# A change to a kernel

A Trainium2 kernel in raw Bass. Each change is traced through the code before it is run; then its result is given, and at the end why.

## The inputs

The reference program's inputs, by name, type and shape:

~~~text
L0_attn_a_x: float32 [2, 512, 256]
L0_attn_a_block_values: float32 [128, 64, 64, 16]
L0_attn_a_cols: int32 [128]
L0_attn_a_rows: int32 [128]
L0_attn_b_Wq: float32 [2048, 256]
L0_attn_b_Wk: float32 [512, 256]
L0_attn_b_Wv: float32 [512, 256]
L0_attn_b_Wo: float32 [256, 2048]
L0_attn_b_q_scale: float32 [128]
L0_attn_b_k_scale: float32 [128]
L0_ffn_gate_w: float32 [16, 256]
L0_ffn_w13: float32 [16, 352, 256]
L0_ffn_w2: float32 [16, 256, 176]
L0_ffn_sw13: float32 [704, 256]
L0_ffn_sw2: float32 [256, 352]
~~~

## The kernel

This version passes the check below. Parts that the changes do not touch are left out, as marked.

~~~python
from contextlib import ExitStack
import concourse.bass as bass
from concourse import mybir
F32 = mybir.dt.float32
F32R = mybir.dt.float32r
BF16 = mybir.dt.bfloat16
I32 = mybir.dt.int32
ALU = mybir.AluOpType
ACT = mybir.ActivationFunctionType
AX_X = mybir.AxisListType.X
P = 128
B, C, D = 2, 512, 256
NT = B * C // P
GC = C // P
KH = D // P
NBLK, BS, KS = 128, 64, 16
NCB = C // BS
NST = KS // 2
HO = BS // 2
XPITCH = 272
NE, EI, TOPK = 16, 176, 6
# ... lines 22 to 26 left out
HALF = B * C // 2
NH, NKV, HD = 16, 4, 128
REP = NH // NKV
NU = B * REP
NQ = C // P
POFF = [P * (j * (j + 1) // 2) for j in range(NQ + 1)]
TOFF = [P * sum(NQ - i for i in range(k)) for k in range(NQ + 1)]
LN_EPS = 1e-5
QK_EPS = 1e-6
MASKED = -1e30
def layernorm_engines(tag, ctx, nc, cm, pm, ps):
    sb = lambda n, s, d: ctx.enter_context(nc.sbuf_tensor(f"{tag}_{n}", s, d))
    stats, moments = sb("stats", [P, NT, 6], F32), sb("moments", [P, NT, 2], F32)
    var_eps, rstd = sb("var_eps", [P, NT], F32), sb("rstd", [P, NT], F32)
    xn = sb("xn", [P, NT, D], F32)
    xt_hi, xt_lo = sb("xt_hi", [P, KH, B * C], F32R), sb("xt_lo", [P, KH, B * C], F32R)
# ... lines 43 to 79 stand in the diff
def conv_phase(nc, cm, pm, ps, ins, wconv):
    with ExitStack() as ctx:
        sb = lambda n, s, d: ctx.enter_context(nc.sbuf_tensor(f"cv_{n}", s, d))
        x_dup = sb("x_dup", [P, B, NCB, D], F32)
        xc_hi, xc_lo = sb("xc_hi", [P, NCB, B, XPITCH], F32R), sb("xc_lo", [P, NCB, B, XPITCH], F32R)
# ... lines 85 to 93 left out
        ones = sb("ones", [P, 1], F32)
        zeros = sb("zeros", [P, D * B], BF16)
        any_high = sb("any_high", [1, 1], I32)
        stats, moments = sb("stats", [P, B * NCB, 6], F32), sb("moments", [P, B * NCB, 2], F32)
        var_eps, rstd = sb("var_eps", [P, B * NCB], F32), sb("rstd", [P, B * NCB], F32)
# ... lines 99 to 104 left out
        X = pm["X"]
        block = ctx.enter_context(nc.Block())
        BANKS = 4
        OB = HO // BANKS
        @block.sync
# ... lines 110 to 117 stand in the diff
                    sp.dma_start(raw[h][:], wconv[bass.ds(i * 4 + h, 1)].rearrange("a n f -> (a n) f"))\
# ... lines 119 to 130 stand in the diff
                             ACT.Copy).then_inc(s["xc_hi_done"], 1)
# ... lines 132 to 149 left out
        def _(g):
            g.iota(pair_iota[:], pattern=[[1, NCB * NCB]], base=0, channel_multiplier=0).then_inc(s["iota_done"], 1)
            g.memset(ones[:], 1.0).then_inc(s["const_done"], 1)
            g.memset(zeros[:], 0.0).then_inc(s["const_done"], 1)
            g.memset(pm["minus_half"][:], -0.5).then_inc(s["const_done"], 1)
# ... lines 155 to 162 stand in the diff
                                pattern=[[-1, P]], channel_multiplier=1)
            g.affine_select(out=pm["causal"][:], in_=pm["causal"][:], compare_op=ALU.is_ge, fill=MASKED, base=0,
                            pattern=[[-1, P]], channel_multiplier=1)
            g.wait_ge(s["var_ready"], 1)
            g.tensor_tensor(rstd[:], var_eps[:], pm["minus_half"][:, 0:B * NCB], ALU.pow).then_inc(s["rstd_ready"], 1)
        @block.vector
        def _(v):
# ... lines 170 to 190 left out
            v.tensor_scalar(var_eps[:], moments[:, :, 1], LN_EPS, None, ALU.add).then_inc(s["var_ready"], 1)
# ... lines 192 to 196 left out
            def low_stage(st, slot):
                for q in range(2 * BANKS):
                    v.wait_ge(s["ws_hi_done"], st * 2 * BANKS + q + 1)
                    h, bk = divmod(q, BANKS)
                    o0 = h * HO + bk * OB
                    v.tensor_tensor(ws_lo[slot][:, :, o0:o0 + OB].rearrange("p c o -> p o c"),
                                    ps[bk][:].rearrange("p (o c) -> p o c", o=OB),
# ... lines 204 to 210 stand in the diff
                v.wait_ge(s["xc_hi_done"], n + 1)
                v.tensor_tensor(xc_lo[k * BS:(k + 1) * BS, :, b, lo:lo + D], x_dup[k * BS:(k + 1) * BS, b, :, :],
                                xc_hi[k * BS:(k + 1) * BS, :, b, lo:lo + D].bitcast(F32),
                                ALU.subtract).then_inc(s["xc_lo_done"], 1)
# ... lines 215 to 275 left out
def ffn_phase(nc, cm, pm, ps, ins, tag, out):
    with ExitStack() as ctx:
        sb = lambda n, s, d: ctx.enter_context(nc.sbuf_tensor(f"{tag}_{n}", s, d))
        xt_hi, xt_lo, xt_done, ln = layernorm_engines(tag, ctx, nc, cm, pm, ps)
        WC = KH * 2 * P
        wraw = [sb(f"wraw{i}", [P, WC + D], F32) for i in range(2)]
        w_hi = [sb(f"w_hi{i}", [P, WC + D], F32R) for i in range(2)]
        w_lo = [sb(f"w_lo{i}", [P, WC + D], F32R) for i in range(2)]
        gw, gw_hi, gw_lo = sb("gw", [P, KH * NE], F32), sb("gw_hi", [P, KH, NE], F32R), sb("gw_lo", [P, KH, NE], F32R)
# ... lines 285 to 290 left out
        lmax, lsh, lexp = sb("lmax", [P, NT], F32), sb("lsh", [P, NT, NE], F32), sb("lexp", [P, NT, NE], F32)
# ... lines 292 to 296 left out
        comb = sb("comb", [P, NT, P // NE, NE], F32)
        s = {n: cm(f"{tag}_{n}") for n in (
            "gw_in", "gw_hi_done", "gw_lo_done", "w13_hi_done", "w13_lo_done", "w2_hi_done", "w2_lo_done",
            "logits_ready", "gate_v", "exp_done", "comb_ready", "gate_t", "gate_rows_ready", "gu_ready", "act_done",
# ... lines 301 to 307 stand in the diff
            sp.dma_start(gw[:], ins["gate_w"]).then_inc(s["gw_in"], 16)
            def load(m, slot, w13, w2, rows):
                sp.dma_start(wraw[slot][:, 0:KH * 2 * rows], w13).then_inc(w_in[slot], 16)
                sp.dma_start(wraw[slot][0:rows, WC:WC + D], w2).then_inc(w_in[slot], 16)
# ... lines 312 to 333 left out
        @block.scalar
        def _(a):
            a.wait_ge(s["gw_in"], 16)
            a.activation(gw_hi[:].rearrange("p k e -> p (k e)"), gw[:], ACT.Copy).then_inc(s["gw_hi_done"], 1)
            ln["scalar"](a)
            a.wait_ge(s["gate_v"], 2)
            a.activation(lexp[:], lsh[:], ACT.Exp).then_inc(s["exp_done"], 1)
            def round_w13(m, slot, use, rows, reuse):
                a.wait_ge(w_in[slot], 32 * use)
                if reuse:
                    a.wait_ge(s["gu_ready"], 2 * m - 2)
                a.activation(w_hi[slot][:, 0:KH * 2 * rows], wraw[slot][:, 0:KH * 2 * rows], ACT.Copy)\
# ... lines 346 to 361 left out
            def tile(m, par, u0, next_use, rows, next_rows):
# ... lines 363 to 367 left out
                silu(2 * m + 1, 1, rows, not isinstance(m, int) or m >= 1)
                round_h(2 * m + 1, 1, u0 + 1, rows, not isinstance(m, int) or m >= 2)
            rows_of = list(SHARED) + [P] * NRT
            round_w13(0, 0, 1, rows_of[0], False)
            for m in range(NSH):
                tile(m, m % 2, 2 * (m % 2), (m + 1) // 2 + 1, rows_of[m], rows_of[m + 1])
            with a.Fori(0, NRT // 2 - 1) as i:
                for u in range(2):
# ... lines 376 to 378 left out
                tile(m, m % 2, 2 * (m % 2), (m + 1) // 2 + 1 if m + 1 < NTILE else None, P, P)
        @block.gpsimd
        def _(g):
            g.memset(prob[:], -1.0).then_inc(s["gate_t"], 1)
            ln["pool"](g)
            def low_w13(m, slot, rows):
                g.wait_ge(s["w13_hi_done"], m + 1)
                n = KH * 2 * rows
                g.tensor_tensor(w_lo[slot][:, 0:n], wraw[slot][:, 0:n], w_hi[slot][:, 0:n].bitcast(F32),
                                ALU.subtract).then_inc(s["w13_lo_done"], 1)
# ... lines 389 to 397 left out
            def tile(m, par, routed, has_next, rows, next_rows):
# ... lines 399 to 403 left out
                if routed:
                    scale(2 * m + 1, 1)
            rows_of = list(SHARED) + [P] * NRT
            low_w13(0, 0, rows_of[0])
            for m in range(NSH):
                tile(m, m % 2, False, True, rows_of[m], rows_of[m + 1])
            g.wait_ge(s["gate_rows_ready"], 2)
            with g.Fori(0, NRT // 2 - 1) as i:
# ... lines 412 to 416 left out
        def _(v):
# ... lines 418 to 495 left out
            for q in range(4):
                v.wait_ge(s["y_ready"], q + 1)
                dst = X[:, 2 * q:2 * q + 2, :].rearrange("p t d -> p (t d)")
                v.tensor_tensor(dst, dst, py[q][:], ALU.add).then_inc(s["x_added"], 1)
# ... lines 500 to 514 stand in the diff
                if reuse:
                    t.wait_ge(s["h_ready"], n - 1)
                (vhi, vlo), _ = weight_views(slot, rows)
                tok = slice(half * HALF, (half + 1) * HALF)
                for gu, bank in enumerate((pg, pu)):
                    steps = [(w[:, k, gu, :], x[:, k, tok]) for k in range(KH)
# ... lines 521 to 524 left out
            def down(n, half, m, slot, hslot, rows, first, last):
# ... lines 526 to 529 left out
                for j in range(4):
# ... lines 531 to 533 left out
                    for q, (h, w) in enumerate(trio):
                        mm = t.matmul(bank, h[hslot][0:rows, tok], w, start=first and q == 0 and j % 2 == 0,
                                      stop=last and q == 2, skip_group_check=True)
                    if last and j % 2:
                        mm.then_inc(s["y_ready"], 1)
# ... lines 539 to 545 stand in the diff
                    down(n - 2, n % 2, n // 2 - 1, (n // 2 - 1) % 2, (n - 2) % 4, SHARED[n // 2 - 1], n < 4, False)
# ... lines 547 to 561 left out
def attention_phase(nc, cm, pm, ps, ins):
    with ExitStack() as ctx:
        sb = lambda n, s, d: ctx.enter_context(nc.sbuf_tensor(f"at_{n}", s, d))
# ... lines 565 to 571 stand in the diff
        ones = sb("ones", [P, 1], F32)
        ksum, ksum_eps, krs = sb("ksum", [P, NT], F32), sb("ksum_eps", [P, NT], F32), sb("krs", [P, NT], F32)
        ksq = sb("ksq", [P, NT, HD], F32)
        kn = sb("kn", [P, NT, HD], F32)
        kt_hi, kt_lo = sb("kt_hi", [P, B, C], F32R), sb("kt_lo", [P, B, C], F32R)
        v_hi, v_lo = sb("v_hi", [P, NT, HD], F32R), sb("v_lo", [P, NT, HD], F32R)
        qt_hi, qt_lo = sb("qt_hi", [P, 2, C], F32R), sb("qt_lo", [P, 2, C], F32R)
        qsq = sb("qsq", [P, 2, C], F32)
        qsum, qrs = sb("qsum", [P, 2, NQ], F32), sb("qrs", [P, 2, NQ], F32)
        smax, sbias = sb("smax", [P, 2, NQ], F32), sb("sbias", [P, 2, NQ], F32)
        rsum, rrec = sb("rsum", [P, 2, NQ], F32), sb("rrec", [P, 2, NQ], F32)
        prob = sb("prob", [P, 2, POFF[NQ]], F32)
# ... lines 584 to 595 stand in the diff
        T_CUTS = (0, TOFF[1], TOFF[2], TOFF[4])
# ... lines 597 to 601 left out
        def _(sp):
# ... lines 603 to 605 left out
            sp.dma_start(oraw[:], ins["wo"][0]).then_inc(s["o_in"], 16)
            with sp.Fori(1, NKV) as g:
                sp.wait_ge(s["wq_lo_done"], g)
                sp.dma_start(wraw[:], ins["wqkv"][bass.ds(g, 1)].rearrange("a p f -> (a p) f")).then_inc(s["w_in"], 16)
                sp.wait_ge(s["wo_lo_done"], g)
# ... lines 611 to 623 stand in the diff
                        tt = 2 * q + j
                        a.activation(ksq[:, tt, :], kv[:, j, 0:HD], ACT.Square, accum_out=ksum[:, tt:tt + 1])\
                         .then_inc(s["ksum_done"], 1)
            def round_values(g):
# ... lines 628 to 642 stand in the diff
                        sl = score % 2
                        for j in reversed(range(NQ)):
                            if j % 2:
                                a.wait_ge(s["bias_done"], g * 2 * NU + (2 * score + (NQ - j + 1) // 2))
                            bank, col = S_BANK[j]
                            n = P * (j + 1)
# ... lines 649 to 716 stand in the diff
                 .then_inc(s["ksum_eps_done"], 1)
            def keys_and_values(g):
                v.wait_ge(s["krs_done"], g + 1)
                for tt in range(NT):
                    if tt % 2 == 0:
                        v.wait_ge(s["v_hi_done"], g * 4 + (tt // 2 + 1))
                    kv = ps[tt // 2][:].rearrange("p (t f) -> p t f", t=2)
                    v.tensor_scalar(kn[:, tt, :], kv[:, tt % 2, 0:HD], krs[:, tt:tt + 1], None, ALU.mult)\
                     .then_inc(s["kn_done"], 1)
                for q in range(4):
# ... lines 727 to 779 stand in the diff
                        for j in range(NQ):
# ... lines 781 to 810 stand in the diff
            v.wait_ge(s["acc_free"], 4 * NKV)
            group(NKV - 1, True)
        @block.tensor
        def _(t):
            ln["tensor"](t)
            t.wait_ge(xt_done, 4)
            t.wait_ge(s["ones_ready"], 1)
            def triple(dst, lhs, rhs, start, stop):
                (lh, ll), (rh, rl) = lhs, rhs
# ... lines 820 to 858 stand in the diff
                    for j in reversed(range(NQ)):
                        bank, col = S_BANK[j]
                        if u >= 1 and j >= 1:
                            done = NQ * (u - 1) + (NQ if j == 1 else NQ - j)
                            t.wait_ge(s["exp_done"], g * NU * NQ + done)
# ... lines 864 to 885 left out
                def values(u):
                    b, sl = u // REP, u % 2
                    if u >= 1:
                        t.wait_ge(s["ot_lo_done"], g * NU + u)
                    for i in range(NQ):
                        if i < 3:
                            t.wait_ge(s["pt_lo_done"], g * 3 * NU + (3 * u + i + 1))
                        src = slice(TOFF[i], TOFF[i + 1])
# ... lines 894 to 933 stand in the diff
                            m = triple(ps[Y_BANK + q][:, j * D:(j + 1) * D],
# ... lines 935 to 941 stand in the diff
def build(nc, ins, out):
    with ExitStack() as ctx:
        cm = lambda n: ctx.enter_context(nc.semaphore(n))
        sb = lambda n, s, d: ctx.enter_context(nc.sbuf_tensor(n, s, d))
        ps = [ctx.enter_context(nc.psum_tensor(f"bank{i}", [P, 512], F32)) for i in range(8)]
        pm = {
            "X": sb("X", [P, NT, D], F32),
            "ident": sb("ident", [P, P], F32),
            "ident_b": sb("ident_b", [P, P], BF16),
            "causal": sb("causal", [P, P], BF16),
            "minus_half": sb("minus_half", [P, B * NCB], F32),
# ... lines 953 to 987 left out
    arrays, ins = {}, {}
    for name, value in layouts.items():
        value = np.ascontiguousarray(value)
        arrays[f"in_{name}"] = value
        ins[name] = nc.dram_tensor(f"in_{name}", value.shape, mybir.dt.from_np(value.dtype), kind="ExternalInput").ap()
# ... lines 993 to 995 left out
~~~

## The check

Each version is built for the chip and then run in the instruction-level simulator with its race detector on. The run must end, and the outputs must be finite and agree with the reference within bounds. A version can fail by a data race, a semaphore race, a deadlock, NaN or inf, wrong values, a read of memory that it has not written, or a refusal by the build. The simulator fills memory that was never written with NaN and refuses most reads of bytes that still belong to an earlier tile.

## Change 1, to the kernel above

~~~diff
--- before.py
+++ after.py
@@ -43,37 +43,45 @@
     s = {n: cm(f"{tag}_{n}") for n in
          ("stats_done", "moments_done", "var_ready", "rstd_ready", "xn_ready", "xt_ready", "xt_hi_done", "xt_lo_done")}
     X = pm["X"]
+    HT = NT // 2
     def vector(v):
+        for half in range(2):
+            tiles = range(half * HT, half * HT + HT)
+            for t in tiles:
+                v.bn_stats(stats[:, t, :], X[:, t, :]).then_inc(s["stats_done"], 1)
+            for t in tiles:
+                v.wait_ge(s["stats_done"], t + 1)
+                v.bn_aggr(moments[:, t, :], stats[:, t, :]).then_inc(s["moments_done"], 1)
+            v.wait_ge(s["moments_done"], half * HT + HT)
+            v.tensor_scalar(var_eps[:, half * HT:half * HT + HT], moments[:, half * HT:half * HT + HT, 1], LN_EPS, None,
+                            ALU.add).then_inc(s["var_ready"], 1)
         for t in range(NT):
-            v.bn_stats(stats[:, t, :], X[:, t, :]).then_inc(s["stats_done"], 1)
-        for t in range(NT):
-            v.wait_ge(s["stats_done"], t + 1)
-            v.bn_aggr(moments[:, t, :], stats[:, t, :]).then_inc(s["moments_done"], 1)
-        v.wait_ge(s["moments_done"], NT)
-        v.tensor_scalar(var_eps[:], moments[:, :, 1], LN_EPS, None, ALU.add).then_inc(s["var_ready"], 1)
-        v.wait_ge(s["rstd_ready"], 1)
-        for t in range(NT):
+            if t % HT == 0:
+                v.wait_ge(s["rstd_ready"], t // HT + 1)
             v.tensor_scalar(xn[:, t, :], X[:, t, :], moments[:, t, 0:1], rstd[:, t:t + 1],
                             ALU.subtract, ALU.mult).then_inc(s["xn_ready"], 1)
         for b in range(KH * 2):
-            kh, half = b % KH, b // KH
+            half, kh = divmod(b, KH)
             v.wait_ge(s["xt_hi_done"], b + 1)
             dst = slice(half * HALF, half * HALF + HALF)
             v.tensor_tensor(xt_lo[:, kh, dst], ps[b][:], xt_hi[:, kh, dst].bitcast(F32),
                             ALU.subtract).then_inc(s["xt_lo_done"], 1)
     def pool(g):
-        g.wait_ge(s["var_ready"], 1)
-        g.tensor_tensor(rstd[:], var_eps[:], pm["minus_half"][:, 0:NT], ALU.pow).then_inc(s["rstd_ready"], 1)
+        for half in range(2):
+            part = slice(half * HT, half * HT + HT)
+            g.wait_ge(s["var_ready"], half + 1)
+            g.tensor_tensor(rstd[:, part], var_eps[:, part], pm["minus_half"][:, part], ALU.pow)\
+             .then_inc(s["rstd_ready"], 1)
     def tensor(t):
         for b in range(KH * 2):
-            kh, half = b % KH, b // KH
-            t.wait_ge(s["xn_ready"], 4 * half + 4)
-            for j in range(4):
-                m = t.transpose(ps[b][:, j * P:(j + 1) * P], xn[:, 4 * half + j, kh * P:(kh + 1) * P], pm["ident"][:])
+            half, kh = divmod(b, KH)
+            t.wait_ge(s["xn_ready"], HT * half + HT)
+            for j in range(HT):
+                m = t.transpose(ps[b][:, j * P:(j + 1) * P], xn[:, HT * half + j, kh * P:(kh + 1) * P], pm["ident"][:])
             m.then_inc(s["xt_ready"], 1)
     def scalar(a):
         for b in range(KH * 2):
-            kh, half = b % KH, b // KH
+            half, kh = divmod(b, KH)
             a.wait_ge(s["xt_ready"], b + 1)
             a.activation(xt_hi[:, kh, half * HALF:half * HALF + HALF], ps[b][:], ACT.Copy).then_inc(s["xt_hi_done"], 1)
     return xt_hi, xt_lo, s["xt_lo_done"], dict(vector=vector, pool=pool, tensor=tensor, scalar=scalar)
@@ -110,8 +118,13 @@
         def _(sp):
             sp.dma_start(colrow[:, 0:1], ins["cols"].rearrange("(n a) -> n a", a=1)).then_inc(s["cr_in"], 16)
             sp.dma_start(colrow[:, 1:2], ins["rows"].rearrange("(n a) -> n a", a=1)).then_inc(s["cr_in"], 16)
+            for b in range(B):
+                for k in range(2):
+                    sp.dma_start(x_dup[k * BS:(k + 1) * BS, b, :, :],
+                                 ins["x"][b].rearrange("(c i) t -> i c t", i=BS)).then_inc(s["xd_in"], 16)
             for h in range(4):
                 sp.dma_start(raw[h][:], wconv[h]).then_inc(raw_in[h], 16)
+            sp.dma_start(X[:], ins["x"].rearrange("b (g p) t -> p (b g) t", p=P)).then_inc(s["x_in"], 16)
             with sp.Fori(1, NST // 2) as i:
                 for h in range(4):
                     sp.wait_ge(s["summed"], i * 4 * BANKS + (h - 4 + 1) * BANKS)
@@ -119,12 +132,8 @@
                       .then_inc(raw_in[h], 16)
         @block.scalar
         def _(a):
-            for b in range(B):
-                for k in range(2):
-                    a.dma_start(x_dup[k * BS:(k + 1) * BS, b, :, :],
-                                ins["x"][b].rearrange("(c i) t -> i c t", i=BS)).then_inc(s["xd_in"], 16)
-            a.dma_start(X[:], ins["x"].rearrange("b (g p) t -> p (b g) t", p=P)).then_inc(s["x_in"], 16)
             def round_input(b, k):
+                a.wait_ge(s["pads_ready"], 2)
                 a.wait_ge(s["xn_ready"], NCB * (b + 1))
                 lo = KS - 1 - k
                 a.activation(xc_hi[k * BS:(k + 1) * BS, :, b, lo:lo + D], x_dup[k * BS:(k + 1) * BS, b, :, :],
@@ -155,8 +164,8 @@
             g.memset(pm["ident"][:], 0.0).then_inc(s["const_done"], 1)
             g.memset(pm["ident_b"][:], 0.0).then_inc(s["const_done"], 1)
             g.memset(pm["causal"][:], 0.0).then_inc(s["const_done"], 1)
-            g.memset(xc_hi[:].bitcast(F32), 0.0).then_inc(s["pads_ready"], 1)
-            g.memset(xc_lo[:].bitcast(F32), 0.0).then_inc(s["pads_ready"], 1)
+            for x in (xc_hi, xc_lo):
+                g.memset(x[:, :, :, 0:KS - 1].bitcast(F32), 0.0).then_inc(s["pads_ready"], 1)
             g.wait_ge(s["const_done"], 6)
             for m in (pm["ident"], pm["ident_b"]):
                 g.affine_select(out=m[:], in_=m[:], compare_op=ALU.not_equal, fill=1.0, base=0,
@@ -204,7 +213,6 @@
                                     ws_hi[slot][:, :, o0:o0 + OB].bitcast(F32).rearrange("p c o -> p o c"),
                                     ALU.subtract).then_inc(s["ws_lo_done"], 1)
             low_stage(0, 0)
-            v.wait_ge(s["pads_ready"], 2)
             for n in range(2 * B):
                 b, k = divmod(n, 2)
                 lo = KS - 1 - k
@@ -301,7 +309,7 @@
             "scaled_done", "h_ready", "h_hi_done", "h_lo_done", "down_done", "y_ready", "x_added", "out_done")}
         w_in = [cm(f"{tag}_w_in{i}") for i in range(2)]
         X = pm["X"]
-        pg, pu, py = ps[0:2], ps[2:4], ps[4:8]
+        pg, pu, py = ps[0:4:2], ps[1:4:2], ps[4:8]
         block = ctx.enter_context(nc.Block())
         @block.sync
         def _(sp):
@@ -500,15 +508,16 @@
         @block.tensor
         def _(t):
             ln["tensor"](t)
-            t.wait_ge(s["gw_lo_done"], 1)
-            t.wait_ge(xt_done, 4)
-            for tt in range(NT):
-                tok = slice(tt * P, (tt + 1) * P)
-                steps = [(x[:, k, tok], w[:, k, :]) for k in range(KH)
-                         for x, w in ((xt_hi, gw_hi), (xt_lo, gw_hi), (xt_hi, gw_lo))]
-                for q, (x, w) in enumerate(steps):
-                    m = t.matmul(py[3][:, tt * NE:(tt + 1) * NE], x, w, start=q == 0, stop=q == len(steps) - 1)
-            m.then_inc(s["logits_ready"], 1)
+            def gate_logits():
+                t.wait_ge(s["gw_lo_done"], 1)
+                t.wait_ge(xt_done, 2 * KH)
+                for tt in range(NT):
+                    tok = slice(tt * P, (tt + 1) * P)
+                    steps = [(x[:, k, tok], w[:, k, :]) for k in range(KH)
+                             for x, w in ((xt_hi, gw_hi), (xt_lo, gw_hi), (xt_hi, gw_lo))]
+                    for q, (x, w) in enumerate(steps):
+                        m = t.matmul(py[3][:, tt * NE:(tt + 1) * NE], x, w, start=q == 0, stop=q == len(steps) - 1)
+                m.then_inc(s["logits_ready"], 1)
             def gate_up(n, half, m, slot, rows, reuse):
                 if half == 0:
                     t.wait_ge(s["w13_lo_done"], m + 1)
@@ -539,7 +548,11 @@
                 if not last:
                     mm.then_inc(s["down_done"], 1)
             for n in range(2 * NSH):
+                if n < 2:
+                    t.wait_ge(xt_done, KH * (n + 1))
                 gate_up(n, n % 2, n // 2, (n // 2) % 2, SHARED[n // 2], n >= 2)
+                if n == 0:
+                    gate_logits()
                 if n == 1:
                     t.wait_ge(s["gate_v"], 2)
                 if n >= 2:
@@ -565,7 +578,8 @@
         xt_hi, xt_lo, xt_done, ln = layernorm_engines("at", ctx, nc, cm, pm, ps)
         GW = (REP + 2) * HD
         wraw = sb("wraw", [P, KH * GW], F32)
-        wq_hi, wq_lo = sb("wq_hi", [P, KH, GW], F32R), sb("wq_lo", [P, KH, GW], F32R)
+        wq_hi, wq_lo = sb("wq_hi", [P, KH, REP * HD], F32R), sb("wq_lo", [P, KH, REP * HD], F32R)
+        wkv_hi, wkv_lo = sb("wkv_hi", [P, KH, 2 * HD], F32R), sb("wkv_lo", [P, KH, 2 * HD], F32R)
         oraw = sb("oraw", [P, REP * D], F32)
         wo_hi, wo_lo = sb("wo_hi", [P, REP, D], F32R), sb("wo_lo", [P, REP, D], F32R)
         scales, kq_scale = sb("scales", [P, 2], F32), sb("kq_scale", [P, 1], F32)
@@ -584,12 +598,14 @@
         pt_hi, pt_lo = sb("pt_hi", [P, 2, TOFF[NQ]], F32R), sb("pt_lo", [P, 2, TOFF[NQ]], F32R)
         ot_hi, ot_lo = sb("ot_hi", [P, NU, C], F32R), sb("ot_lo", [P, NU, C], F32R)
         s = {n: cm(f"at_{n}") for n in (
-            "scale_in", "scale_ready", "ones_ready", "w_in", "o_in", "acc_free", "wq_hi_done", "wq_lo_done",
+            "scale_in", "scale_ready", "ones_ready", "w_in", "o_in", "acc_free", "wq_hi_done", "wq_lo_done", "wkv_hi_done", "wkv_lo_done",
             "wo_hi_done", "wo_lo_done", "kv_ready", "ksum_done", "ksum_eps_done", "krs_done", "kn_done", "kt_ready",
             "kt_hi_done", "kt_lo_done", "v_hi_done", "v_lo_done", "q_ready", "qsq_done", "qt_hi_done", "qt_lo_done",
             "qsum_ready", "qsum_done", "qrs_done", "s_ready", "max_done", "bias_done", "exp_done", "rec_done",
             "prob_done", "pt_ready", "pt_hi_done", "pt_lo_done", "o_ready", "ot_hi_done", "ot_lo_done", "y_ready")}
         X = pm["X"]
+        raw_q = wraw[:].rearrange("p (k f) -> p k f", k=KH)[:, :, 0:REP * HD]
+        raw_kv = wraw[:].rearrange("p (k f) -> p k f", k=KH)[:, :, REP * HD:GW]
         S_BANK = ((0, 0), (0, P), (1, 0), (2, 0))
         QSUM_COL = 3 * P
         Q_BANK, T_BANK, O_BANK, Y_BANK = 3, 4, 7, 4
@@ -611,13 +627,13 @@
                 sp.dma_start(oraw[:], ins["wo"][bass.ds(g, 1)].rearrange("a p f -> (a p) f")).then_inc(s["o_in"], 16)
         @block.scalar
         def _(a):
-            def round_weights(g, reuse):
+            def round_kv_weights(g):
                 a.wait_ge(s["w_in"], g * 16 + 16)
-                if reuse:
-                    a.wait_ge(s["q_ready"], g * NU)
-                a.activation(wq_hi[:].rearrange("p k f -> p (k f)"), wraw[:], ACT.Copy).then_inc(s["wq_hi_done"], 1)
-            def square_keys(g):
-                for q in range(4):
+                a.activation(wkv_hi[:], raw_kv, ACT.Copy).then_inc(s["wkv_hi_done"], 1)
+            def round_q_weights(g):
+                a.activation(wq_hi[:], raw_q, ACT.Copy).then_inc(s["wq_hi_done"], 1)
+            def square_keys(g, banks):
+                for q in banks:
                     a.wait_ge(s["kv_ready"], g * 4 + (q + 1))
                     kv = ps[q][:].rearrange("p (t f) -> p t f", t=2)
                     for j in range(2):
@@ -628,15 +644,19 @@
                 for q in range(4):
                     kv = ps[q][:].rearrange("p (t f) -> p t f", t=2)
                     a.activation(v_hi[:, 2 * q:2 * q + 2, :], kv[:, :, HD:2 * HD], ACT.Copy).then_inc(s["v_hi_done"], 1)
-            def group(g, last):
-                def query(u):
-                    a.wait_ge(s["q_ready"], g * NU + (u + 1))
-                    a.activation(qsq[:, u % 2, :], ps[Q_BANK][:], ACT.Square).then_inc(s["qsq_done"], 1)
-                    a.activation(qt_hi[:, u % 2, :], ps[Q_BANK][:], ACT.Copy).then_inc(s["qt_hi_done"], 1)
-                query(0)
+            def query(g, u):
+                a.wait_ge(s["q_ready"], g * NU + (u + 1))
+                a.activation(qsq[:, u % 2, :], ps[Q_BANK][:], ACT.Square).then_inc(s["qsq_done"], 1)
+                a.activation(qt_hi[:, u % 2, :], ps[Q_BANK][:], ACT.Copy).then_inc(s["qt_hi_done"], 1)
+            def open_group(g):
                 for b in range(B):
                     a.wait_ge(s["kt_ready"], g * B + (b + 1))
                     a.activation(kt_hi[:, b, :], ps[b][:], ACT.Copy, scale=kq_scale[:, 0:1]).then_inc(s["kt_hi_done"], 1)
+                query(g, 0)
+            def output(g, u):
+                a.wait_ge(s["o_ready"], g * NU + (u + 1))
+                a.activation(ot_hi[:, u, :], ps[O_BANK][:], ACT.Copy).then_inc(s["ot_hi_done"], 1)
+            def group(g, last):
                 for k in range(NU + 1):
                     score, turn, value, ahead = steps_of(k)
                     if score is not None:
@@ -649,68 +669,83 @@
                             a.activation(prob[:, sl, POFF[j]:POFF[j + 1]], ps[bank][:, col:col + n], ACT.Exp,
                                          bias=sbias[:, sl, j:j + 1], scale=qrs[:, sl, j:j + 1],
                                          accum_out=rsum[:, sl, j:j + 1]).then_inc(s["exp_done"], 1)
-                    if k == 1:
-                        a.wait_ge(s["o_in"], g * 16 + 16)
-                        a.wait_ge(s["acc_free"], g * 4 + 4)
-                        a.activation(wo_hi[:].rearrange("p h d -> p (h d)"), oraw[:], ACT.Copy)\
-                         .then_inc(s["wo_hi_done"], 1)
                     if ahead is not None:
-                        query(ahead)
+                        query(g, ahead)
+                    if k == NU and not last:
+                        square_keys(g + 1, (0, 1))
                     if value is not None:
-                        a.wait_ge(s["o_ready"], g * NU + (value + 1))
-                        a.activation(ot_hi[:, value, :], ps[O_BANK][:], ACT.Copy).then_inc(s["ot_hi_done"], 1)
+                        output(g, value)
                     if turn is not None:
                         for c in range(3):
                             a.wait_ge(s["pt_ready"], g * 3 * NU + (3 * turn + c + 1))
                             n = T_CUTS[c + 1] - T_CUTS[c]
                             a.activation(pt_hi[:, turn % 2, T_CUTS[c]:T_CUTS[c + 1]], ps[T_BANK + c][:, 0:n], ACT.Copy)\
                              .then_inc(s["pt_hi_done"], 1)
+                    if k == 1:
+                        a.wait_ge(s["o_in"], g * 16 + 16)
+                        a.wait_ge(s["acc_free"], g * 4 + 4)
+                        a.activation(wo_hi[:].rearrange("p h d -> p (h d)"), oraw[:], ACT.Copy)\
+                         .then_inc(s["wo_hi_done"], 1)
+                    if k == 2 and not last:
+                        round_kv_weights(g + 1)
                     if k == NU - 1 and not last:
-                        round_weights(g + 1, True)
+                        round_q_weights(g + 1)
                 if not last:
-                    square_keys(g + 1)
-                a.wait_ge(s["o_ready"], g * NU + NU)
-                a.activation(ot_hi[:, NU - 1, :], ps[O_BANK][:], ACT.Copy).then_inc(s["ot_hi_done"], 1)
+                    square_keys(g + 1, (2, 3))
+                output(g, NU - 1)
                 if not last:
                     round_values(g + 1)
+                    open_group(g + 1)
+            round_kv_weights(0)
+            round_q_weights(0)
             ln["scalar"](a)
-            round_weights(0, False)
-            square_keys(0)
+            square_keys(0, range(4))
             round_values(0)
             a.wait_ge(s["scale_ready"], 1)
+            open_group(0)
             with a.Fori(0, NKV - 1) as g:
                 group(g, False)
             group(NKV - 1, True)
         @block.gpsimd
         def _(p):
             p.memset(ones[:], 1.0).then_inc(s["ones_ready"], 1)
+            def low_kv_weights(g):
+                p.wait_ge(s["wkv_hi_done"], g + 1)
+                p.tensor_tensor(wkv_lo[:], raw_kv, wkv_hi[:].bitcast(F32), ALU.subtract).then_inc(s["wkv_lo_done"], 1)
+            def low_q_weights(g):
+                p.wait_ge(s["wq_hi_done"], g + 1)
+                p.tensor_tensor(wq_lo[:], raw_q, wq_hi[:].bitcast(F32), ALU.subtract).then_inc(s["wq_lo_done"], 1)
+            low_kv_weights(0)
             ln["pool"](p)
+            low_q_weights(0)
             def key_factors(g):
                 p.wait_ge(s["ksum_eps_done"], g + 1)
                 p.tensor_tensor(krs[:], ksum_eps[:], pm["minus_half"][:, 0:NT], ALU.pow).then_inc(s["krs_done"], 1)
+            def query_factor(g, u):
+                p.wait_ge(s["qsum_done"], g * NU + (u + 1))
+                p.tensor_tensor(qrs[:, u % 2, :], qsum[:, u % 2, :], pm["minus_half"][:, 0:NQ], ALU.pow)\
+                 .then_inc(s["qrs_done"], 1)
             def group(g, last):
-                for u in range(NU):
-                    p.wait_ge(s["qsum_done"], g * NU + (u + 1))
-                    p.tensor_tensor(qrs[:, u % 2, :], qsum[:, u % 2, :], pm["minus_half"][:, 0:NQ], ALU.pow)\
-                     .then_inc(s["qrs_done"], 1)
+                for u in range(1, NU):
+                    query_factor(g, u)
                     if u == 2:
                         p.wait_ge(s["wo_hi_done"], g + 1)
                         p.tensor_tensor(wo_lo[:].rearrange("p h d -> p (h d)"), oraw[:],
                                         wo_hi[:].rearrange("p h d -> p (h d)").bitcast(F32), ALU.subtract)\
                          .then_inc(s["wo_lo_done"], 1)
+                    if u == 4 and not last:
+                        low_kv_weights(g + 1)
                 if not last:
+                    low_q_weights(g + 1)
                     key_factors(g + 1)
+                    query_factor(g + 1, 0)
             key_factors(0)
+            query_factor(0, 0)
             with p.Fori(0, NKV - 1) as g:
                 group(g, False)
             group(NKV - 1, True)
         @block.vector
         def _(v):
-            def low_weights(g):
-                v.wait_ge(s["wq_hi_done"], g + 1)
-                v.tensor_tensor(wq_lo[:].rearrange("p k f -> p (k f)"), wraw[:],
-                                wq_hi[:].rearrange("p k f -> p (k f)").bitcast(F32), ALU.subtract)\
-                 .then_inc(s["wq_lo_done"], 1)
             def key_sums(g):
                 v.wait_ge(s["ksum_done"], g * NT + NT)
                 v.tensor_scalar(ksum_eps[:], ksum[:], 1.0 / HD, QK_EPS, ALU.mult, ALU.add)\
@@ -727,53 +762,62 @@
                     kv = ps[q][:].rearrange("p (t f) -> p t f", t=2)
                     v.tensor_tensor(v_lo[:, 2 * q:2 * q + 2, :], kv[:, :, HD:2 * HD],
                                     v_hi[:, 2 * q:2 * q + 2, :].bitcast(F32), ALU.subtract).then_inc(s["v_lo_done"], 1)
-            def group(g, last):
-                def query_low(u):
-                    v.wait_ge(s["qt_hi_done"], g * NU + (u + 1))
-                    v.tensor_tensor(qt_lo[:, u % 2, :], ps[Q_BANK][:], qt_hi[:, u % 2, :].bitcast(F32), ALU.subtract)\
-                     .then_inc(s["qt_lo_done"], 1)
-                def query_sum(u):
-                    v.wait_ge(s["qsum_ready"], g * NU + (u + 1))
-                    v.tensor_scalar(qsum[:, u % 2, :], ps[1][:, QSUM_COL:QSUM_COL + NQ], HD * QK_EPS, None, ALU.add)\
-                     .then_inc(s["qsum_done"], 1)
-                def output_low(u):
-                    v.wait_ge(s["ot_hi_done"], g * NU + (u + 1))
-                    v.tensor_tensor(ot_lo[:, u, :], ps[O_BANK][:], ot_hi[:, u, :].bitcast(F32),
-                                    ALU.subtract).then_inc(s["ot_lo_done"], 1)
-                def transposed_low(u):
-                    for c in range(3):
-                        v.wait_ge(s["pt_hi_done"], g * 3 * NU + (3 * u + c + 1))
-                        n = T_CUTS[c + 1] - T_CUTS[c]
-                        dst = slice(T_CUTS[c], T_CUTS[c + 1])
-                        v.tensor_tensor(pt_lo[:, u % 2, dst], ps[T_BANK + c][:, 0:n],
-                                        pt_hi[:, u % 2, dst].bitcast(F32), ALU.subtract)\
-                         .then_inc(s["pt_lo_done"], 1)
-                query_low(0)
+            def query_low(g, u):
+                v.wait_ge(s["qt_hi_done"], g * NU + (u + 1))
+                v.tensor_tensor(qt_lo[:, u % 2, :], ps[Q_BANK][:], qt_hi[:, u % 2, :].bitcast(F32), ALU.subtract)\
+                 .then_inc(s["qt_lo_done"], 1)
+            def query_sum(g, u):
+                v.wait_ge(s["qsum_ready"], g * NU + (u + 1))
+                v.tensor_scalar(qsum[:, u % 2, :], ps[1][:, QSUM_COL:QSUM_COL + NQ], HD * QK_EPS, None, ALU.add)\
+                 .then_inc(s["qsum_done"], 1)
+            def open_group(g):
                 for b in range(B):
                     v.wait_ge(s["kt_hi_done"], g * B + (b + 1))
                     v.scalar_tensor_tensor(out=kt_lo[:, b, :], in0=ps[b][:], scalar=kq_scale[:, 0:1],
                                            in1=kt_hi[:, b, :].bitcast(F32), op0=ALU.mult, op1=ALU.subtract)\
                      .then_inc(s["kt_lo_done"], 1)
-                query_sum(0)
+                query_low(g, 0)
+            def output_low(g, u):
+                v.wait_ge(s["ot_hi_done"], g * NU + (u + 1))
+                v.tensor_tensor(ot_lo[:, u, :], ps[O_BANK][:], ot_hi[:, u, :].bitcast(F32),
+                                ALU.subtract).then_inc(s["ot_lo_done"], 1)
+            def transposed_low(g, u, cuts):
+                for c in cuts:
+                    v.wait_ge(s["pt_hi_done"], g * 3 * NU + (3 * u + c + 1))
+                    n = T_CUTS[c + 1] - T_CUTS[c]
+                    dst = slice(T_CUTS[c], T_CUTS[c + 1])
+                    v.tensor_tensor(pt_lo[:, u % 2, dst], ps[T_BANK + c][:, 0:n],
+                                    pt_hi[:, u % 2, dst].bitcast(F32), ALU.subtract)\
+                     .then_inc(s["pt_lo_done"], 1)
+            def add_output(g, q):
+                v.wait_ge(s["y_ready"], g * 4 + (q + 1))
+                dst = X[:, 2 * q:2 * q + 2, :].rearrange("p t d -> p (t d)")
+                v.tensor_tensor(dst, dst, ps[Y_BANK + q][:], ALU.add).then_inc(s["acc_free"], 1)
+            def maxima(g, u, tiles):
+                sl = u % 2
+                for j in tiles:
+                    bank, col = S_BANK[j]
+                    v.wait_ge(s["s_ready"], g * NU * NQ + (NQ * u + (NQ if j < 2 else NQ - j)))
+                    v.tensor_reduce(smax[:, sl, j:j + 1], ps[bank][:, col:col + P * (j + 1)], AX_X, ALU.max)\
+                     .then_inc(s["max_done"], 1)
+                v.wait_ge(s["qrs_done"], g * NU + (u + 1))
+                v.wait_ge(s["max_done"], g * NU * NQ + (NQ * u + NQ - j))
+                v.scalar_tensor_tensor(out=sbias[:, sl, j:j + 2], in0=smax[:, sl, j:j + 2], scalar=-1.0,
+                                       in1=qrs[:, sl, j:j + 2], op0=ALU.mult, op1=ALU.mult)\
+                 .then_inc(s["bias_done"], 1)
+            def group(g, last):
                 for k in range(NU + 1):
                     score, turn, value, ahead = steps_of(k)
                     if score is not None:
+                        maxima(g, score, (3, 2))
+                    if value is not None:
+                        transposed_low(g, value, (0,))
+                    if score is not None:
+                        maxima(g, score, (1, 0))
+                    if value is not None:
+                        transposed_low(g, value, (1, 2))
+                    if score is not None:
                         sl = score % 2
-                        for j in reversed(range(NQ)):
-                            bank, col = S_BANK[j]
-                            v.wait_ge(s["s_ready"], g * NU * NQ + (NQ * score + (NQ if j < 2 else NQ - j)))
-                            v.tensor_reduce(smax[:, sl, j:j + 1], ps[bank][:, col:col + P * (j + 1)], AX_X, ALU.max)\
-                             .then_inc(s["max_done"], 1)
-                            if j == NQ - 1:
-                                v.wait_ge(s["qrs_done"], g * NU + (score + 1))
-                            if j % 2 == 0:
-                                v.wait_ge(s["max_done"], g * NU * NQ + (NQ * score + NQ - j))
-                                v.scalar_tensor_tensor(out=sbias[:, sl, j:j + 2], in0=smax[:, sl, j:j + 2],
-                                                       scalar=-1.0, in1=qrs[:, sl, j:j + 2], op0=ALU.mult,
-                                                       op1=ALU.mult).then_inc(s["bias_done"], 1)
-                    if value is not None:
-                        transposed_low(value)
-                    if score is not None:
                         v.wait_ge(s["exp_done"], g * NU * NQ + NQ * (score + 1))
                         v.reciprocal(rrec[:, sl, :], rsum[:, sl, :]).then_inc(s["rec_done"], 1)
                         v.wait_ge(s["rec_done"], g * NU + (score + 1))
@@ -781,30 +825,32 @@
                             pj = prob[:, sl, POFF[j]:POFF[j + 1]]
                             v.tensor_scalar(pj, pj, rrec[:, sl, j:j + 1], None, ALU.mult).then_inc(s["prob_done"], 1)
                     if ahead is not None:
-                        query_low(ahead)
+                        query_low(g, ahead)
                     if value is not None:
-                        output_low(value)
+                        output_low(g, value)
                     if ahead is not None:
-                        query_sum(ahead)
-                    if k == NU - 1 and not last:
-                        low_weights(g + 1)
-                transposed_low(NU - 1)
+                        query_sum(g, ahead)
+                transposed_low(g, NU - 1, (0, 1, 2))
                 if not last:
                     key_sums(g + 1)
-                output_low(NU - 1)
+                output_low(g, NU - 1)
                 if not last:
                     keys_and_values(g + 1)
-                for q in range(4):
-                    v.wait_ge(s["y_ready"], g * 4 + (q + 1))
-                    dst = X[:, 2 * q:2 * q + 2, :].rearrange("p t d -> p (t d)")
-                    v.tensor_tensor(dst, dst, ps[Y_BANK + q][:], ALU.add).then_inc(s["acc_free"], 1)
+                for q in range(3):
+                    add_output(g, q)
+                if not last:
+                    open_group(g + 1)
+                add_output(g, 3)
+                if not last:
+                    query_sum(g + 1, 0)
             v.wait_ge(s["scale_in"], 32)
             v.tensor_tensor(kq_scale[:], scales[:, 0:1], scales[:, 1:2], ALU.mult).then_inc(s["scale_ready"], 1)
             ln["vector"](v)
             v.sem_inc(s["acc_free"], 4)
-            low_weights(0)
             key_sums(0)
             keys_and_values(0)
+            open_group(0)
+            query_sum(0, 0)
             with v.Fori(0, NKV - 1) as g:
                 v.wait_ge(s["acc_free"], g * 4 + 4)
                 group(g, False)
@@ -820,39 +866,42 @@
                 for q, (l, r) in enumerate(((lh, rh), (ll, rh), (lh, rl))):
                     m = t.matmul(dst, l, r, start=start and q == 0, stop=stop and q == 2)
                 return m
-            def keys_and_values(g, reuse):
-                t.wait_ge(s["wq_lo_done"], g + 1)
-                if reuse:
-                    t.wait_ge(s["exp_done"], g * NU * NQ)
-                    t.wait_ge(s["qt_lo_done"], g * NU)
-                    t.wait_ge(s["qsum_done"], g * NU)
-                for q in range(4):
+            def keys_and_values(g, banks):
+                for q in banks:
                     for j in range(2):
                         tok = slice((2 * q + j) * P, (2 * q + j + 1) * P)
                         for k in range(KH):
                             m = triple(ps[q][:, j * 2 * HD:(j + 1) * 2 * HD],
                                        (xt_hi[:, k, tok], xt_lo[:, k, tok]),
-                                       (wq_hi[:, k, REP * HD:GW], wq_lo[:, k, REP * HD:GW]), k == 0, k == KH - 1)
+                                       (wkv_hi[:, k, :], wkv_lo[:, k, :]), k == 0, k == KH - 1)
                     m.then_inc(s["kv_ready"], 1)
+            def query(g, u):
+                b, h = divmod(u, REP)
+                if u >= 1:
+                    t.wait_ge(s["qt_lo_done"], g * NU + u)
+                tok = slice(b * C, (b + 1) * C)
+                col = slice(h * HD, (h + 1) * HD)
+                for k in range(KH):
+                    m = triple(ps[Q_BANK][:], (wq_hi[:, k, col], wq_lo[:, k, col]),
+                               (xt_hi[:, k, tok], xt_lo[:, k, tok]), k == 0, k == KH - 1)
+                m.then_inc(s["q_ready"], 1)
+            def query_sum(g, u):
+                t.wait_ge(s["qsq_done"], g * NU + (u + 1))
+                if u >= 1:
+                    t.wait_ge(s["exp_done"], g * NU * NQ + (NQ * (u - 1) + 2))
+                for j in range(NQ):
+                    m = t.matmul(ps[1][:, QSUM_COL + j:QSUM_COL + j + 1], qsq[:, u % 2, j * P:(j + 1) * P],
+                                 ones[:, 0:1], start=True, stop=True)
+                m.then_inc(s["qsum_ready"], 1)
+            def open_group(g):
+                t.wait_ge(s["v_lo_done"], g * 4 + 4)
+                for b in range(B):
+                    for j in range(NQ):
+                        m = t.transpose(ps[b][:, j * P:(j + 1) * P], kn[:, b * NQ + j, :], pm["ident"][:])
+                    m.then_inc(s["kt_ready"], 1)
+                t.wait_ge(s["wq_lo_done"], g + 1)
+                query(g, 0)
             def group(g, last):
-                def query(u):
-                    b, h = divmod(u, REP)
-                    if u >= 1:
-                        t.wait_ge(s["qt_lo_done"], g * NU + u)
-                    tok = slice(b * C, (b + 1) * C)
-                    col = slice(h * HD, (h + 1) * HD)
-                    for k in range(KH):
-                        m = triple(ps[Q_BANK][:], (wq_hi[:, k, col], wq_lo[:, k, col]),
-                                   (xt_hi[:, k, tok], xt_lo[:, k, tok]), k == 0, k == KH - 1)
-                    m.then_inc(s["q_ready"], 1)
-                def query_sum(u):
-                    t.wait_ge(s["qsq_done"], g * NU + (u + 1))
-                    if u >= 1:
-                        t.wait_ge(s["exp_done"], g * NU * NQ + (NQ * (u - 1) + 2))
-                    for j in range(NQ):
-                        m = t.matmul(ps[1][:, QSUM_COL + j:QSUM_COL + j + 1], qsq[:, u % 2, j * P:(j + 1) * P],
-                                     ones[:, 0:1], start=True, stop=True)
-                    m.then_inc(s["qsum_ready"], 1)
                 def scores(u):
                     b, sl = u // REP, u % 2
                     t.wait_ge(s["qt_lo_done"], g * NU + (u + 1))
@@ -894,40 +943,35 @@
                         m = triple(ps[O_BANK][:, i * P:C], (v_hi[:, b * NQ + i, :], v_lo[:, b * NQ + i, :]),
                                    (pt_hi[:, sl, src], pt_lo[:, sl, src]), i == 0, i == NQ - 1)
                     m.then_inc(s["o_ready"], 1)
-                t.wait_ge(s["kn_done"], g * NT + NT)
-                t.wait_ge(s["v_lo_done"], g * 4 + 4)
-                query(0)
-                for b in range(B):
-                    for j in range(NQ):
-                        m = t.transpose(ps[b][:, j * P:(j + 1) * P], kn[:, b * NQ + j, :], pm["ident"][:])
-                    m.then_inc(s["kt_ready"], 1)
-                t.wait_ge(s["kt_lo_done"], g * B + B)
-                query_sum(0)
                 for k in range(NU + 1):
                     score, turn, value, ahead = steps_of(k)
                     if score is not None:
                         scores(score)
                     if ahead is not None:
-                        query(ahead)
+                        query(g, ahead)
                     if k == 1:
                         t.wait_ge(s["acc_free"], g * 4 + 4)
+                    if k == NU and not last:
+                        t.wait_ge(s["wkv_lo_done"], g + 2)
+                        t.wait_ge(s["exp_done"], g * NU * NQ + NU * NQ)
+                        keys_and_values(g + 1, (0, 1))
                     if value is not None:
                         values(value)
                     if turn is not None:
                         transposes(turn)
                     if ahead is not None:
-                        query_sum(ahead)
+                        query_sum(g, ahead)
                 if not last:
-                    keys_and_values(g + 1, True)
+                    keys_and_values(g + 1, (2, 3))
                 values(NU - 1)
                 t.wait_ge(s["wo_lo_done"], g + 1)
                 for q in range(4):
+                    if q == 3 and not last:
+                        open_group(g + 1)
                     b, j0 = divmod(2 * q, NQ)
                     t.wait_ge(s["ot_lo_done"], g * NU + (REP * (b + 1)))
                     if q == 0:
                         t.wait_ge(s["pt_lo_done"], g * 3 * NU + 3 * NU)
-                    if q == 3:
-                        t.wait_ge(s["ot_lo_done"], g * NU + NU)
                     for j in range(2):
                         tok = slice((j0 + j) * P, (j0 + j + 1) * P)
                         for h in range(REP):
@@ -935,7 +979,14 @@
                                        (ot_hi[:, b * REP + h, tok], ot_lo[:, b * REP + h, tok]),
                                        (wo_hi[:, h, :], wo_lo[:, h, :]), h == 0, h == REP - 1)
                     m.then_inc(s["y_ready"], 1)
-            keys_and_values(0, False)
+                if not last:
+                    t.wait_ge(s["kt_lo_done"], g * B + 2 * B)
+                    query_sum(g + 1, 0)
+            t.wait_ge(s["wkv_lo_done"], 1)
+            keys_and_values(0, range(4))
+            open_group(0)
+            t.wait_ge(s["kt_lo_done"], B)
+            query_sum(0, 0)
             with t.Fori(0, NKV - 1) as g:
                 group(g, False)
             group(NKV - 1, True)
~~~

### Trace

1. The hunks, in order.
 - Layernorm: `HT = NT // 2` = 4. Statistics, `var_eps` and `rstd` run in halves, `var_ready` and `rstd_ready` reach 2, and `half, kh = divmod(b, KH)` is used with banks `ps[0..3]`.
 - Conv sync/scalar: the `x_dup` and `X` loads move from `a` to `sp`, and `round_input` gains `a.wait_ge(s["pads_ready"], 2)`.
 - Conv pool: the memsets of `xc_hi`, `xc_lo` shrink to columns 0..14.
 - Conv vector: its `pads_ready` wait goes.
 - FFN banks: `pg` = banks 0, 2 and `pu` = banks 1, 3.
 - FFN tensor: the router matmuls become `gate_logits()`, called after `gate_up(0)`. `xt_done` is awaited at 2 and then 4.
 - Attention allocations: `wkv_hi`/`wkv_lo` are split from `wq_hi`/`wq_lo`, with two new semaphores and the raw views.
 - Attention scalar, pool, vector, tensor: the weight split is spread over engines, the next group is opened early, and key/value banks are computed in pairs (0,1) and (2,3).

2. Layernorm. `divmod(b, KH)` gives (b//2, b%2), the same values as before, so banks 0,1 are half 0 and banks 2,3 are half 1. Vector issues stats 0..3, aggregates at `stats_done` 1..4, waits `moments_done` 4, and writes `var_eps[:, 0:4]`. The second half waits for 8. Pool passes at `var_ready` 1 and 2 and writes `rstd` 0:4 and 4:8. Vector waits `rstd_ready` 1 at t=0 and 2 at t=4. `minus_half` has B*NCB = 16 columns, so slice 4:8 fits. PE waits `xn_ready` 4, then 8. This closes.

3. Conv pads. Does anything read a column no longer zeroed? With k=0 data sits in 15..270, and with k=1 in 14..269; the memset covers 0..14. So column 271 stays unwritten everywhere, and 270 on the k=1 partitions. A window of D at shift 2*st, st at most 7, would end at 14+256-1 = 269. The matmul lines are left out, so only that geometry can be set down. Column 14 is written by the memset and by `round_input(b, 1)`; the new `pads_ready` 2 wait orders them. Vector writes `xc_lo` after `xc_hi_done`, which follows that wait, so the removed wait is covered.

4. Conv loads. `sp` issues four `x_dup` DMAs before the raw blocks. Both queues are HWDGE, and `xd_in` still totals 64. The lines waiting on it are left out.

5. FFN banks. Bank selection inside `gate_up` is left out; by `half`, n=0 would use banks 0 and 1. The wait `t.wait_ge(xt_done, KH * (n + 1))` gives 2 for n=0, by which time vector has finished reading banks 0 and 1 and has written the `xt_lo` half-0 columns for both k. For n=1 it gives 4. Data and banks are ordered.

6. FFN order. Which weights does `gate_up(0, 0, 0, 0, SHARED[0], False)` need? Its first lines are `if half == 0: t.wait_ge(s["w13_lo_done"], m + 1)`, so PE waits for 1. Before this it has issued only `ln["tensor"](t)` and the `xt_done` wait; `gate_logits()` stands after the call.

7. Who supplies `w13_lo_done` 1? Pool runs `low_w13(0, 0, rows_of[0])`, whose first line is `g.wait_ge(s["w13_hi_done"], m + 1)`, needing 1. That count comes from the scalar's `round_w13`. The scalar program in order is: `gw_hi` activation, `ln["scalar"](a)`, `a.wait_ge(s["gate_v"], 2)`, `a.activation(lexp[:], lsh[:], ACT.Exp)`, and only later `round_w13(0, 0, 1, rows_of[0], False)`. The function is defined after the `gate_v` wait, so no hidden call precedes it.

8. Can `gate_v` reach 2 without the logits? The increments lie in omitted vector lines. The printed lines do tie them down: `lexp` is the exponential of `lsh`, read directly after that wait, and PE awaits the same `gate_v` 2 at n=1 before `down` starts using the `py` banks, which include the logits bank `py[3]`. `lsh` is the shifted logits, made from the bank that `gate_logits` fills and announces with `m.then_inc(s["logits_ready"], 1)`. Hence `gate_v` 2 needs `logits_ready` 1.

9. Run by hand: PE sits at `w13_lo_done` >= 1 (value 0). Pool sits at `w13_hi_done` >= 1 (value 0). Scalar sits at `gate_v` >= 2 (value 0). Vector needs `logits_ready` 1, which PE issues only past its own wait. Could the diff have moved the scalar wait? The hunk offsets are +8 on both sides of this region (301 to 309, 500 to 508), and no hunk lies between. The cycle is closed. In the old order PE issued the logits first, needing only `gw_lo_done` and `xt_done`, so scalar went on to `round_w13`.

10. Attention weights. `sp` reloads `wraw` after `wq_lo_done` g. Pool issues `low_kv_weights` before `low_q_weights`, and scalar's reads precede each through `wkv_hi_done` and `wq_hi_done`. The Trainium skill gives each Q7 core strict FIFO, so the later completion covers the earlier read. `wkv_hi` is overwritten at k=2, after scalar saw all four `kv_ready`. `wq_hi` is overwritten at k=7. `steps_of` is left out, but scalar has to have met `q_ready` g*8+8 in `query(g, 7)` for the score of unit 7.

11. Attention banks. `keys_and_values(g + 1, (0, 1))` waits `exp_done` (g+1)*32. The last exps follow `bias_done`, which follows `qrs_done` and so `qsum_done`; the removed `qsum_done` wait is covered. Bank 3 is free because `scores(7)` waited `qt_lo_done` g*8+8. `open_group` waits `v_lo_done`, issued after all `kn` writes in vector's FIFO. Output bank 7 for q=3 waits `ot_lo_done` g*8+8.

12. Attention progress. In `maxima`, `j` ends at 2 and then 0, giving `max_done` counts 2 and 4. `transposed_low(g, value, (0,))` between them needs `pt_hi_done` from scalar's previous step, so it holds up nothing. Vector reaches `open_group(g + 1)` after `y_ready` 3 of the group, and PE opens exactly there. Pool's `low_kv_weights` at u=4 needs scalar's k=2 only. No cycle shows here. SBUF for `wq` plus `wkv` is unchanged in total.

13. Weighing. Conv and attention show no fault in the printed lines. The FFN shows a four-engine wait cycle that does not depend on timing: PE on `w13_lo_done`, pool on `w13_hi_done`, scalar on `gate_v`, vector on `logits_ready`. It is met the first time the phase runs. The forecast is a hang in the feed-forward phase.

Verdict before the run: it deadlocks (chance of passing: 3 in 100).

### Result

The version deadlocked.

~~~text
DeadlockException: Deadlock detected!
simulate(): machine quiescent with 49 timeline(s) still parked — deadlock:
  core 0 I-1474: parked on SemWait { wait: SyncWait { sync_type: semaphore, id: 143, ant_name: Some("f1_w2_lo_done"), wait_mode: sem_ge_imm, wait_value: Some(1), wait_reg: None }, receive_overhead_ns: 0 }
  core 0 I-1526: parked on SemWait { wait: SyncWait { sync_type: semaphore, id: 145, ant_name: Some("f1_gate_v"), wait_mode: sem_ge_imm, wait_value: Some(2), wait_reg: None }, receive_overhead_ns: 8 }
  core 0 I-1691: parked on SemWait { wait: SyncWait { sync_type: semaphore, id: 140, ant_name: Some("f1_w13_hi_done"), wait_mode: sem_ge_imm, wait_value: Some(1), wait_reg: None }, receive_overhead_ns: 35 }
[cut]
~~~

## Trying a fix

Steps 6 to 9 found this: `f1_gate_v` >= 2 at I-1526 is scalar's wait, `f1_w13_hi_done` >= 1 at I-1691 pool's. The print is cut. Scalar must round tile 0's weights before awaiting `gate_v`; restoring the logits first would undo the early `gate_up`.

~~~diff
--- before.py
+++ after.py
@@ -345,6 +345,4 @@
             a.activation(gw_hi[:].rearrange("p k e -> p (k e)"), gw[:], ACT.Copy).then_inc(s["gw_hi_done"], 1)
             ln["scalar"](a)
-            a.wait_ge(s["gate_v"], 2)
-            a.activation(lexp[:], lsh[:], ACT.Exp).then_inc(s["exp_done"], 1)
             def round_w13(m, slot, use, rows, reuse):
                 a.wait_ge(w_in[slot], 32 * use)
@@ -378,4 +376,6 @@
             rows_of = list(SHARED) + [P] * NRT
             round_w13(0, 0, 1, rows_of[0], False)
+            a.wait_ge(s["gate_v"], 2)
+            a.activation(lexp[:], lsh[:], ACT.Exp).then_inc(s["exp_done"], 1)
             for m in range(NSH):
                 tile(m, m % 2, 2 * (m % 2), (m + 1) // 2 + 1, rows_of[m], rows_of[m + 1])
~~~

The first `round_w13` needs only `w_in[0]` at 32, so `w13_hi_done` and then `w13_lo_done` reach 1, `gate_up` runs and the logits follow. `lexp` still waits for `gate_v` 2, and no count changes. The left-out scalar lines between are likely only definitions. The remaining risk is an attention fault hidden so far; steps 10 to 12 found none there. Chance of passing: 87 in 100.

The patched version passed the check.

The pass confirms that reordering Scalar breaks the cycle, and that no later fault shows in this check; the patched version was not run on a chip. It cures the fault and keeps `gate_logits()` behind the first `gate_up`. The exponential into `lexp` gives up its place ahead of tile 0's rounding. The text guessed that the left-out Scalar lines between hold definitions; the pass agrees but does not show them. No other printed place shows the slip.

## Why change 1 failed

The rule comes from the code: an engine's program stops at an unmet wait, so waits that each stand ahead of the increment another one needs can never be met. Before the change PE issued the logits ahead of any `gate_up`, which let Scalar pass its wait and go on to the rounding. The waits are real instructions, so a chip would hang too (not run).

The trace in hindsight. The forecast was right, and by the real cause; steps 6 to 9 decided it. The value 0 that step 9 gives for `gate_v` is not printed; the message shows only that 2 was not reached. Of the cycle's four waits its printed part names Scalar's and Pool's; PE's is read from the code and Vector's is inferred, and the third printed wait, on `f1_w2_lo_done`, was not traced. Step 7 took the `w13_hi_done` increment, and step 8 the `gate_v` increments, from left-out lines; the deadlock and the patched version's pass support both. Step 3 guessed the convolution window, step 4 lacked the `xd_in` waits, step 5 the bank selection, and steps 10 and 12 lean on the unprinted `steps_of`. The deadlock settles none of those; the pass of the patched version, with those places untouched, supports them in the simulator only.

To carry over. When work is moved behind a wait on one engine, follow that wait's increment through every producing engine's program order, and check that none of them first waits for a result of the moved work.
